# A change to a kernel

A Trainium2 kernel in raw Bass. Each change is traced through the code before it is run; then its result is given, and at the end why.

## The inputs

The reference program's inputs, by name, type and shape:

~~~text
x: float32 [128, 768]
src: int32 [2176]
dst: int32 [2176]
edge_attr_256: float32 [2176, 256]
L0_gnn_Wn: float32 [768, 768]
L0_gnn_bn: float32 [768]
L0_gnn_We: float32 [768, 256]
L0_gnn_be: float32 [768]
L0_gnn_W1: float32 [3, 768, 1536]
L0_gnn_b1: float32 [3, 768]
L0_gnn_ln_g: float32 [3, 768]
L0_gnn_ln_b: float32 [3, 768]
L0_gnn_W2: float32 [3, 768, 768]
L0_gnn_b2: float32 [3, 768]
L0_gnn_Wqkv: float32 [2304, 768]
L0_gnn_bqkv: float32 [2304]
L0_gnn_Wo: float32 [768, 768]
L0_gnn_bo: float32 [768]
L1_gnn_W: float32 [64, 64]
L1_gnn_attn_l: float32 [1, 12, 64]
L1_gnn_attn_r: float32 [1, 12, 64]
L1_gnn_W_res: float32 [64, 64]
L2_gnn_W1: float32 [768, 768]
L2_gnn_att_src1: float32 [768]
L2_gnn_att_dst1: float32 [768]
L2_gnn_b1: float32 [768]
L2_gnn_W2: float32 [768, 768]
L2_gnn_att_src2: float32 [768]
L2_gnn_att_dst2: float32 [768]
L2_gnn_b2: float32 [768]
L3_gnn_W1: float32 [768, 1024]
L3_gnn_a_src1: float32 [4, 256]
L3_gnn_a_dst1: float32 [4, 256]
L3_gnn_b1: float32 [1024]
L3_gnn_g1: float32 [1024]
L3_gnn_be1: float32 [1024]
L3_gnn_Wr1: float32 [768, 1024]
L3_gnn_br1: float32 [1024]
L3_gnn_W2: float32 [1024, 768]
L3_gnn_a_src2: float32 [1, 768]
L3_gnn_a_dst2: float32 [1, 768]
L3_gnn_b2: float32 [768]
L3_gnn_g2: float32 [768]
L3_gnn_be2: float32 [768]
L3_gnn_Wr2: float32 [1024, 768]
L3_gnn_br2: float32 [768]
~~~

## The kernel

This version passes the check below. Parts that the changes do not touch are left out, as marked.

~~~python
import concourse.bass as bass
from concourse import mybir
from contextlib import ExitStack
F32 = mybir.dt.float32
BF16 = mybir.dt.bfloat16
F32R = mybir.dt.float32r
I32 = mybir.dt.int32
ALU = mybir.AluOpType
ACT = mybir.ActivationFunctionType
AX = mybir.AxisListType
P = 128
D = 768
DE = 256
E = 2176
EC = E // P
KC = D // P
HALF = D // 2
HC = 3
LAYERS = 3
H0, DH = 8, 96
# ... lines 21 to 30 left out
U_WN, U_WE, U_LAYER, U_Q, U_K, U_V, U_WO, U_C1, U_C2 = 0, 3, 9, 36, 39, 42, 45, 48, 51
U_G1, U_R1, U_G2, U_R2, U_END = 54, 58, 62, 66, 70
# ... lines 33 to 39 left out
def layer_low(l, j):
    if j == REGION - 1:
        return "pool_low", 2 * l + 1
    if j == 1 and l > 0:
        return "pool_low", 2 * l
# ... lines 45 to 51 stand in the diff
    if u in POOL_LOWS:
        return "pool_late_low", POOL_LOWS.index(u) + 1
    return "late_low", [v for v in LATE if v not in POOL_LOWS].index(u) + 1
def high_place(u):
    if U_V <= u < U_V + 3:
        return (u - U_V) * UNIT
    if U_WO <= u < U_WO + 3:
        return (3 + u - U_WO) * UNIT
    if U_G1 <= u < U_R1:
        return (REGION + u - U_G1) * UNIT
    if U_G2 <= u < U_R2:
        return (u - U_G2) * UNIT
# ... lines 64 to 68 left out
ROWS = [
    [("bn", D)] + [("b1", LAYERS * D), ("b2", LAYERS * D)] + [("bo", D), ("c2b", D)],
    [("bqkv", 3 * D), ("g1b", D3), ("g2b", D), ("r2b", D), ("ln2b", D)],
# ... lines 72 to 85 left out
ATT_AT = {"c1": (0, 2 * D), "c2": (2 * D, 2 * D), "g1": (4 * D, 2 * D3), "g2": (4 * D + 2 * D3, 2 * D)}
CONV = {"c1": 0, "c2": 1, "g1": 2, "g2": 4}
CONV_H = {"c1": 0, "c2": 2, "g1": 4, "g2": 6}
W_START, W_WEIGHTS, W_EDGES, W_COUNTS, W_NORM, W_PROB, W_BLOCK, W_COPY, W_B1 = 6, 3, 3, 2, 10, 4, 12, 2, 6
DST = 32
TERMS = {"c1": 1, "c2": 2}
GAIN2_AT = 6 * D + 2 * D3
def gnn_kernel(nc, x_in, src_in, dst_in, edge_in, stream_in, cols_in, rows_in, blk_in, blka_in, att_in, out):
    ctx = ExitStack()
    with ctx:
# ... lines 96 to 98 left out
        def sem(name):
            if name not in sems:
                sems[name] = ctx.enter_context(nc.semaphore(name))
            return sems[name]
# ... lines 103 to 121 left out
        ident = sb("ident", [P, P])
        identb = sb("identb", [P, P], BF16)
# ... lines 124 to 128 left out
        cnt, edge_sum = graph_sum[:, 0:P], graph_sum[:, P:P + DE]
# ... lines 130 to 132 left out
        mask1 = sb("mask1", [P, 4, P], BF16)
# ... lines 134 to 138 left out
        actT = sb("actT", [P, KC, P])
        hidT, (bias_high,) = sb_under("hidT", [P, K3, P], [("bias_high", [P, D3], F32R)])
        norm, (first_high,) = sb_under("norm", [P, D3], [("first_high", [P, K3, P], F32R)])
        h_nat, (bias_low, ones_r) = sb_under("h_nat", [P, D3], [("bias_low", [P, D], F32R), ("ones_r", [P, D3 - D], F32R)])
        edge_sumT = hidT[:, KC:K3, :]
# ... lines 144 to 157 left out
        RG = 2 * H1 * P + 4 * D + 4 * H0 * P - D
        with nc.sbuf_tensor("edge_parts", [P, EC * (2 * P + DE)], F32R) as edge_parts:
            pass
        region, (_, act_parts) = sb_under("region", [P, RG], [
            ("region_head", [P, RG - 6 * D], F32), ("act_parts", [P, 6 * D], F32R)])
        deep_high, deep_low = (act_parts[:, i * D3:(i + 1) * D3].rearrange("p (k n) -> p k n", k=K3) for i in (1, 2))
        assert 3 * D3 <= 4 * D
        agg_high, agg_low, hid_high, hid_low, act_high, act_low = (
            act_parts[:, i * D:(i + 1) * D].rearrange("p (k n) -> p k n", k=KC) for i in range(6))
        act_highs = [act_high if l else first_high for l in range(LAYERS)]
        def part(at, n):
            return region[:, at:at + n]
# ... lines 170 to 176 left out
        rows_f, rows_r = part(TAIL, sum(ROW_COLS)), part(TAIL + sum(ROW_COLS), sum(ROW_COLS))
        colf = part(TAIL + 2 * sum(ROW_COLS), P)
        assert TAIL + 2 * sum(ROW_COLS) + P <= RG
        junk = [nodes[:, 0:HALF], nodes[:, HALF:D]]
        w_l = part(0, H1 * P).rearrange("p (h n) -> p h n", h=H1)
        w_r = part(H1 * P, H1 * P).rearrange("p (h n) -> p h n", h=H1)
        A0 = 2 * H1 * P
        q_nat, k_nat, v_nat = (part(A0 + i * D, D) for i in range(3))
        qT, kT, prob, probT = (part(A0 + 3 * D + i * H0 * P, H0 * P).rearrange("p (h n) -> p h n", h=H0)
                               for i in range(4))
        e12 = part(A0, H1 * P).rearrange("p (h n) -> p h n", h=H1)
        alphaT12 = part(A0 + H1 * P, H1 * P).rearrange("p (h n) -> p h n", h=H1)
        e4, diag4, alphaT4 = (part(i * 4 * P, 4 * P).rearrange("p (h n) -> p h n", h=4) for i in range(3))
        V0 = 12 * P
        att = {"c1": att_c1[:, :], "c2": pair[:, :, :].rearrange("p a n -> p (a n)")[:, 0:2 * D],
               "g1": part(V0, 2 * D3), "g2": part(V0 + 2 * D3, 2 * D)}
        gain2 = part(V0 + 2 * D3 + 2 * D, D)
        assert V0 + 2 * D3 + 3 * D <= RG - 6 * D + D3
        watt = {n: sb("watt_" + n, [P, KC, DST + 1]) for n in ("c1", "c2")}
# ... lines 196 to 198 left out
        bank = [ctx.enter_context(nc.psum_tensor(f"bank{i}", [P, 512], F32)) for i in range(8)]
        A, T, G = bank[0:4], bank[4:6], bank[6:8]
        NB = [G[0], G[1], A[0], A[1]]
        head_sum = [G[0], G[1], T[0]]
        QUAD = 4 * O1
        hidden_banks = [A[0:2] if l % 2 == 0 else G for l in range(LAYERS)]
        spare_banks = [G if l % 2 == 0 else A[0:2] for l in range(LAYERS)]
# ... lines 206 to 210 left out
        def _(sp):
# ... lines 212 to 262 left out
            for l in range(LAYERS - 1):
# ... lines 264 to 266 left out
                if l == 0:
                    load_vectors("c1")
# ... lines 269 to 272 left out
            for u in range(U_Q, U_V):
                layer_read(LAYERS - 1, u % REGION)
                load(unit_index(u), place(u), u % REGION)
            load_vectors("c2")
            sp.wait_ge(sem("hidden_proj"), 2 * LAYERS)
            for u in range(U_C1, U_C2):
                sp.wait_ge(sem(f"weights{u % REGION}_in"), 16 * (U_Q // REGION + (1 if u % REGION < PRELUDE else 0)))
                load(unit_index(u), place(u), u % REGION)
            for u in range(U_V, U_V + 3):
# ... lines 282 to 284 left out
            for u in range(U_C2, U_C2 + 3):
                follow(u)
            sp.wait_ge(sem("q_proj"), 2)
            for u in range(U_WO, U_WO + 3):
                follow(u)
            sp.wait_ge(sem("v_proj"), 2)
            for u in (*range(U_G1, U_G1 + 3), *range(U_G1 + 6, U_G1 + REGION)):
                follow(u)
            sp.wait_ge(sem("out_proj"), 2)
            for u in range(U_G1 + 3, U_G1 + 6):
# ... lines 295 to 307 left out
            for u in range(U_G1 + REGION, U_R2 + 1):
# ... lines 309 to 315 left out
        def _(pool):
# ... lines 317 to 324 left out
            for n in ("c1", "c2"):
# ... lines 326 to 332 left out
            def reciprocal_deviation(n):
                pool.wait_ge(sem("ln_var"), n + 1)
                pool.tensor_tensor(rstd[:, :], mv[:, 1:2], mhalf[:, :], ALU.pow).then_inc(sem("ln_rstd"), 1)
            def subtract_high(l, j):
                u = slice(j * UNIT, (j + 1) * UNIT)
                pool.wait_ge(sem("weight_high"), REGION * l + (j + 1))
                pool.tensor_tensor(lows_r[:, u], ring[:, u], highs_r[:, u].bitcast(F32), ALU.subtract
                                   ).then_inc(sem("pool_low"), 1)
            for l in range(LAYERS):
                reciprocal_deviation(l)
# ... lines 343 to 355 stand in the diff
        def _(pe):
            def keep_warm(bank_, n):
                for _ in range(n):
                    pe.matmul(bank_[:, :], warm[:, 0:P], warm[:, :], start=True, stop=True)
            def arrived(u, j):
                pe.wait_ge(sem(f"weights{j}_in"), 16 * (u // REGION + (1 if j < PRELUDE else 0)))
            def add_row(dst, name, at, n, start=False, stop=True, open_group=False):
                g, off = ROW_AT[name]
                b = ROW_BASE[g]
                return pe.matmul(dst[:, 0:n], ones3[b:b + 3, :], row3[b:b + 3, bass.ds(at + off, n)],
                                 start=start, stop=stop, skip_group_check=open_group)
            def first_rows(banks, name, at, w, stop=False):
                for half in range(2):
                    add_row(banks[half], name, at + half * w, w, start=True, stop=stop)
            def products(u0, bank_, lhsT, chunks, half, w, ks, ready=None, stop=False):
                for k in ks:
                    b = (half * chunks + k) * w
                    u = u0 + b // UNIT
                    if b % UNIT == 0 or k == ks[0]:
                        arrived(u, u % REGION)
                    if ready is not None:
                        ready(k)
# ... lines 378 to 381 left out
            def project(u0, banks, lhsT, chunks, done, row=None, at=0, more=None, w=HALF, ready=None):
                for half in range(2):
                    mm = products(u0, banks[half], lhsT, chunks, half, w, range(chunks),
                                  ready if half == 0 else None, stop=row is None)
                    if row is not None:
                        mm = add_row(banks[half], row, at + half * w, w)
                    mm.then_inc(sem(done), 1)
                    if more is not None:
                        more(half)
# ... lines 391 to 393 left out
            def late_products(u0, bank_, parts_, chunks, half, w, passes=("high", "low"), ready=None, ks=None,
                              stop=False, after_rows=False):
                high, low = parts_
                ks = range(chunks) if ks is None else ks
                for which in passes:
                    for k in ks:
                        b = (half * chunks + k) * w
                        u = u0 + b // UNIT
                        wh, wl = late_rounded(u, b % UNIT, w), place(u) + b % UNIT
                        if ready is not None:
                            ready(which, k)
                        if which == "high":
                            if (b % UNIT == 0 or k == ks[0]) and u in LATE:
                                pe.wait_ge(sem(low_signal(u)[0]), low_signal(u)[1])
                            elif b % UNIT == 0 or k == ks[0]:
                                layer_unit(LAYERS, u % REGION)
                            pe.matmul(bank_[:, 0:w], high[:, k, :], wh,
                                      start=(k == 0 and not after_rows), stop=False)
                            mm = pe.matmul(bank_[:, 0:w], high[:, k, :], rounded(wl, w), start=False, stop=False)
                        else:
                            mm = pe.matmul(bank_[:, 0:w], low[:, k, :], wh, start=False,
                                           stop=(stop and k == chunks - 1))
                return mm
            def late_project(u0, banks, parts_, done, row=None, at=0, ready=None, more=None):
                for half in range(2):
                    mm = late_products(u0, banks[half], parts_, KC, half, HALF, ready=ready if half == 0 else None,
                                       stop=row is None, after_rows=row is None)
                    if row is not None:
                        mm = add_row(banks[half], row, at + half * HALF, HALF)
                    mm.then_inc(sem(done), 1)
                    if more is not None:
                        more(half)
# ... lines 426 to 431 left out
            def halves_of_actT(n):
                def ready(k):
                    if k % HC == 0:
                        pe.wait_ge(sem("actT"), n + k // HC)
                return ready
            def transposes(src, banks, done, per=HC, n=KC):
                for c in range(n):
                    mm = pe.transpose(banks[c // per][:, (c % per) * P:(c % per + 1) * P],
# ... lines 440 to 468 left out
            pe.wait_ge(sem("ident"), 1)
# ... lines 470 to 494 left out
            pe.transpose(G[1][:, 0:P], cnt, ident[:, :]).then_inc(sem("graph_T"), 1)
            pe.transpose(G[0][:, 0:P], edge_sum[:, 0:P], ident[:, :])
            pe.transpose(G[0][:, P:2 * P], edge_sum[:, P:2 * P], ident[:, :]).then_inc(sem("graph_T"), 1)
# ... lines 498 to 516 left out
            def high_products(l, bank_, b0, xs, opens=False):
                for k, (high, _, ready, _) in enumerate(xs):
                    b = b0 + k * HALF
                    ready()
                    if b % UNIT == 0 or k == 0:
                        layer_unit(l, b // UNIT)
                    pe.matmul(bank_[:, 0:HALF], high, highs_r[:, b:b + HALF],
                              start=opens and k == 0, stop=True, skip_group_check=True)
                    mm = pe.matmul(bank_[:, 0:HALF], high, lows_r[:, b:b + HALF],
                                   start=False, stop=True, skip_group_check=True)
                return mm
            def low_products(bank_, b0, xs, ks):
                for k in ks:
                    _, low, _, ready = xs[k]
                    b = b0 + k * HALF
                    ready()
                    mm = pe.matmul(bank_[:, 0:HALF], low, highs_r[:, b:b + HALF],
                                   start=False, stop=True, skip_group_check=True)
                return mm
            def after(*waits):
                def ready():
                    for name, value in waits:
                        pe.wait_ge(sem(name), value)
                return ready
            def layer(l):
                xs = [(act_highs[l][:, k, :], act_low[:, k, :],
                       after(*([("act_high", 2 * l + (1 + k // HC))] if k % HC == 0 else [])),
                       after(*([("act_low", 2 * l + (1 + k // HC))] if k % HC == 0 else []))) for k in range(KC)]
# ... lines 545 to 547 left out
                for half in range(2):
                    b0 = half * 2 * KC * HALF
                    high_products(l, hidden_banks[l][half], b0, xs, opens=l == 0).then_inc(sem("hidden_read"), 1)
                    if l == 0:
                        pe.wait_ge(sem("rows_ready"), 48)
                        add_row(hidden_banks[l][half], "b1", half * HALF, HALF, open_group=True)
                    low_products(hidden_banks[l][half], b0, xs, range(2 * KC)).then_inc(sem("hidden_proj"), 1)
                first_rows(A[2:4], "b2", l * D, HALF, stop=True)
                if l + 1 < LAYERS:
                    first_rows(spare_banks[l], "b1", (l + 1) * D, HALF, stop=True)
                keep_warm(T[0], W_NORM - (5 if l + 1 < LAYERS else 3))
                for c in range(KC):
# ... lines 560 to 563 left out
                    if c < 2 and l + 1 < LAYERS:
                        mm = pe.matmul(chunk_bank[l][c], norm[:, c * P:(c + 1) * P], ident[:, :],
                                       start=False, stop=True, skip_group_check=True)
                    else:
                        mm = pe.transpose(chunk_bank[l][c], norm[:, c * P:(c + 1) * P], ident[:, :])
# ... lines 569 to 581 left out
            for half in range(2):
                if half == 1:
                    first_rows(A[0:2], "bqkv", 0, HALF)
                pe.wait_ge(sem("nodes"), 2 * LAYERS + half + 1)
                for c in range(HC):
                    cc = half * HC + c
                    mm = pe.transpose(T[half][:, c * P:(c + 1) * P], nodes[:, cc * P:(cc + 1) * P], ident[:, :])
                mm.then_inc(sem("actT_psum"), 1)
# ... lines 590 to 609 stand in the diff
                for h in range(4 * b, 4 * b + 4):
# ... lines 611 to 628 stand in the diff
                mm.then_inc(sem("attn_psum"), 1)
            for half in range(2):
                pe.wait_ge(sem("attended"), half + 1)
                for c in range(HC):
                    cc = half * HC + c
                    mm = pe.transpose(G[half][:, c * P:(c + 1) * P], norm[:, cc * P:(cc + 1) * P], ident[:, :])
                mm.then_inc(sem("attnT_psum"), 1)
            late_project(U_WO, A[2:4], (hid_high, hid_low), "out_proj", ready=
                         lambda which, k: pe.wait_ge(sem("attnT_" + which), k // HC + 1) if k % HC == 0 else None)
            def x_transposes(n):
                banks, filled = (G, A[2]) if n == 2 else (T, A[0] if n == 1 else G[0])
                if n == 2:
                    first_rows(T, "g1b", 0, 512, stop=True)
                keep_warm(filled, W_BLOCK + (2, 5, 0)[n])
                for half in range(2):
                    pe.wait_ge(sem("x_ready"), 2 * n + half + 1)
                    for c in range(HC):
                        cc = half * HC + c
                        mm = pe.transpose(banks[half][:, c * P:(c + 1) * P], x[:, cc * P:(cc + 1) * P], ident[:, :])
                    mm.then_inc(sem("actT_psum"), 1)
                keep_warm(filled, W_COPY)
            x_transposes(0)
            pe.wait_ge(sem("actT"), 6)
# ... lines 652 to 654 left out
            EB = [G[0], G[1], T[0]]
            for b in range(3):
                pe.matmul(EB[b][:, :], identb[:, :], mask1[:, :, :].rearrange("p h n -> p (h n)"),
                          start=True, stop=True)
                for h in range(4 * b, 4 * b + 4):
                    o = EB[b][:, (h % 4) * P:(h % 4 + 1) * P]
                    pe.matmul(o, w_l[:, h, :], actT[:, h // 2, :], start=False, stop=True, skip_group_check=True)
                    mm = pe.matmul(o, actT[:, h // 2, :], w_r[:, h, :], start=False, stop=True,
                                   skip_group_check=True)
                mm.then_inc(sem("b1_logits"), 1)
            for c in range(KC):
                mm = pe.matmul(A[c // HC][:, (c % HC) * P:(c % HC + 1) * P], actT[:, c, :], bd[:, 0:P],
# ... lines 667 to 669 left out
            for c in range(KC):
                pe.matmul(A[2 + c // 4][:, (c % 4) * P:(c % 4 + 1) * P], actT[:, c, :], bd[:, P:2 * P],
                          start=True, stop=True)
            AB = [A[0], A[1], T[1]]
            def head_transposes_back(b):
                pe.wait_ge(sem("ft"), min(b, 1) + 1)
                pe.wait_ge(sem("b1_weighted"), 4 * b + 4)
                for h in range(4 * b, 4 * b + 4):
                    mm = pe.transpose(AB[b][:, (h % 4) * P:(h % 4 + 1) * P], e12[:, h, :], ident[:, :])
                mm.then_inc(sem("b1_alphaT_psum"), 1)
            def aggregate_heads(b):
                pe.wait_ge(*((sem("b1_alphaT"), b) if b else (sem("b1_first_alphaT"), 1)))
                for h in range(4 * b, 4 * b + 4):
                    mm = pe.matmul(head_sum[b][:, (h % 4) * O1:(h % 4 + 1) * O1], alphaT12[:, h, :],
                                   h_nat[:, h * O1:(h + 1) * O1], start=True, stop=True)
# ... lines 685 to 687 left out
            keep_warm(T[1], 1)
            aggregate_heads(0)
            keep_warm(T[1], 1)
# ... lines 691 to 693 left out
            def terms(lhsT, name, ready=None):
                pe.wait_ge(sem(name + "_watt"), 1)
                for k in range(KC):
                    if ready is not None:
                        ready(k)
                    mm = pe.matmul(G[1][0:DST + 1, 0:P], watt[name][:, k, :], lhsT[:, k, :],
                                   start=(k == 0), stop=(k == KC - 1))
                mm.then_inc(sem("conv_terms"), 1)
            def logits(eb, heads, name):
                pe.wait_ge(sem("masks"), 2)
                pe.matmul(eb[:, 0:heads * P], identb[:, :], mask2[:, 0:heads, :].rearrange("p h n -> p (h n)"),
# ... lines 705 to 717 left out
            def convolve(u0, banks, lhsT, name):
                products(u0, banks[0], lhsT, KC, 0, HALF, range(KC), stop=True).then_inc(sem(name + "_proj"), 1)
# ... lines 720 to 722 left out
                products(u0, banks[1], lhsT, KC, 1, HALF, [KC - 1], stop=True).then_inc(sem(name + "_proj"), 1)
                pe.wait_ge(sem("conv_alphaT"), CONV[name] + 1)
            x_transposes(1)
            pe.wait_ge(sem("actT"), 8)
            terms(actT, "c1")
            convolve(U_C1, A[0:2], actT, "c1")
            for c in range(KC):
                if c % HC == 0:
                    pe.wait_ge(sem("conv_h"), CONV_H["c1"] + c // HC + 1)
# ... lines 732 to 737 left out
            for half in range(2):
                pe.wait_ge(sem("conv_h"), CONV_H["c2"] + half + 1)
                pe.matmul(A[half][:, 0:HALF], alphaT4[:, 0, :], h_nat[:, half * HALF:(half + 1) * HALF],
                          start=True, stop=False)
                add_row(A[half], "c2b", half * HALF, HALF).then_inc(sem("c2_agg"), 1)
# ... lines 743 to 773 left out
            late_products(U_G1, A[0], (act_high, act_low), KC, 0, 512, stop=True, ready=lambda which, k: pe.wait_ge(
# ... lines 775 to 777 left out
            late_products(U_G1, A[1], (act_high, act_low), KC, 1, 512, ["low"], stop=True).then_inc(sem("g1_proj"), 1)
            pe.wait_ge(sem("actT"), 10)
# ... lines 780 to 829 left out
            second_residual(1, ["low"]).then_inc(sem("r2_proj"), 1)
        @block.scalar
        def _(act):
            def copy_actT(n, banks=T):
                for half in range(2):
                    act.wait_ge(sem("actT_psum"), n + half + 1)
                    act.copy(actT[:, half * HC:(half + 1) * HC, :].rearrange("p k n -> p (k n)"),
                             banks[half][:, 0:HALF]).then_inc(sem("actT"), 1)
            def high_part(l, j):
                act.wait_ge(sem(f"weights{j}_in"), 16 * l + (32 if j < PRELUDE else 16))
                u = slice(j * UNIT, (j + 1) * UNIT)
                act.copy(highs_r[:, u], ring[:, u]).then_inc(sem("weight_high"), 1)
# ... lines 842 to 848 left out
            act.copy(ones_r[:, 0:P], onesf[:, :]).then_inc(sem("ones_r"), 1)
            copy_actT(0)
            act.wait_ge(sem("node_bias_in"), 32)
            act.copy(bias_high[0:1, 0:D], node_bias).then_inc(sem("bias_high"), 1)
            def feature_high(i):
                k = slice(EDGE_CUTS[i], EDGE_CUTS[i + 1])
                act.wait_ge(sem(f"edges{i}_in"), 16)
                act.copy(src_edge[:, k, P:P + DE], features[:, k, :]).then_inc(sem("features_high"), 1)
            def copy_nodes(half):
                act.wait_ge(sem("node_proj"), half + 1)
                act.copy(nodes[:, half * HALF:(half + 1) * HALF], A[half][:, 0:HALF]).then_inc(sem("nodes"), 1)
            def node_high(l, half):
                s = slice(half * HC, (half + 1) * HC)
                act.wait_ge(sem("actT_psum"), 2 * l + (3 + half))
                act.copy(act_highs[l][:, s, :].rearrange("p k n -> p (k n)"), T[half][:, 0:HALF]
                         ).then_inc(sem("act_high"), 1)
            def aggregate_high(l, half):
                s = slice(half * HC, (half + 1) * HC)
                act.wait_ge(sem("agg_full"), 2 * l + (half + 1))
                act.copy(agg_high[:, s, :].rearrange("p k n -> p (k n)"),
# ... lines 869 to 878 left out
            act.copy(graph_sum[:, :], A[2][:, 0:P + DE]).then_inc(sem("edge_sum"), 1)
            high_part(0, 1)
            act.wait_ge(sem("graph_T"), 2)
            act.copy(edge_sumT.rearrange("p k n -> p (k n)"), G[0][:, 0:2 * P]).then_inc(sem("edge_sumT"), 1)
            act.wait_ge(sem("wlr_psum"), 1)
            act.copy(degB[:, :], A[3][:, 0:P]).then_inc(sem("degB"), 1)
            act.copy(wlr[:, :], A[3][:, P:P + 2 * H1]).then_inc(sem("wlr"), 1)
            def layer(l):
# ... lines 887 to 902 left out
                for dst, done in ((hid_high, "hid_high"), (hidT, "hid_full")):
                    for c in range(KC):
                        act.wait_ge(sem("hidT_psum"), KC * l + (c + 1 if c < 2 else 4 if c < 4 else 6))
                        act.activation(dst[:, c, :], chunk_bank[l][c], ACT.Relu,
# ... lines 907 to 914 left out
            def high_copies(n, banks, dst, src_ready, done):
                for half in range(2):
                    act.wait_ge(sem(src_ready), n + half + 1)
                    act.copy(dst[:, half * HC:(half + 1) * HC, :].rearrange("p k n -> p (k n)"),
                             banks[half][:, 0:HALF]).then_inc(sem(done), 1)
            def late_high(u):
                act.wait_ge(sem(f"weights{u % REGION}_in"), 16 * (u // REGION + (1 if u % REGION < PRELUDE else 0)))
                act.copy(late_rounded(u, 0, UNIT), ring[:, place(u):place(u) + UNIT]
                         ).then_inc(sem("late_high"), 1)
            high_copies(2 * LAYERS + 2, T, act_high, "actT_psum", "act_high")
            copy_actT(2 * LAYERS + 2)
# ... lines 926 to 955 stand in the diff
                    s = slice(q * O1, (q + 1) * O1)
                    act.copy(w[s, 1 - q:H1:2, :], warm[s, 0:P].unsqueeze(1).broadcast_to([O1, H1 // 2, P])
                             ).then_inc(sem("w_lr"), 1)
                    act.copy(w[s, q:H1:2, :],
                             wlr[s, i * H1 + q:(i + 1) * H1:2].unsqueeze(2).broadcast_to([O1, H1 // 2, P])
                             ).then_inc(sem("w_lr"), 1)
            copy_actT(2 * LAYERS + 4)
            EB = [G[0], G[1], T[0]]
# ... lines 964 to 968 left out
            def copy_ft(b):
                act.wait_ge(sem("ft_psum"), b + 1)
                act.copy(h_nat[:, b * HALF:(b + 1) * HALF], A[b][:, 0:HALF]).then_inc(sem("ft"), 1)
# ... lines 972 to 983 left out
            def copy_alphas(b):
                act.wait_ge(sem("b1_alphaT_psum"), b + 1)
                act.copy(alphaT12[:, 4 * b:4 * b + 4, :].rearrange("p h n -> p (h n)"), AB[b][:, :]
# ... lines 987 to 999 left out
            for u in range(U_G1, U_G1 + 2):
                late_high(u)
            def copy_h(banks, w, half, name):
                act.wait_ge(sem(name + "_proj"), half + 1)
                act.copy(h_nat[:, half * w:(half + 1) * w], banks[half][:, 0:w]).then_inc(sem("conv_h"), 1)
            def raw_logits(heads, name):
                act.wait_ge(sem("conv_logits"), CONV[name] + 1)
                for h in range(heads):
                    if name in watt:
                        ins = act.copy(e4[:, h, :], G[0][:, h * P:(h + 1) * P])
                    else:
                        ins = act.activation(e4[:, h, :], G[0][:, h * P:(h + 1) * P], ACT.Identity,
# ... lines 1012 to 1018 left out
            def copy_alphaT(heads, name):
                act.wait_ge(sem("conv_alphaT_psum"), CONV[name] + 1)
                act.copy(alphaT4[:, 0:heads, :].rearrange("p h n -> p (h n)"), G[1][:, 0:heads * P]
                         ).then_inc(sem("conv_alphaT"), 1)
            copy_actT(2 * LAYERS + 6)
            late_high(U_G1 + 2)
            copy_h(A[0:2], HALF, 0, "c1")
            raw_logits(1, "c1")
            exponentials(1, "c1")
            copy_alphaT(1, "c1")
            copy_h(A[0:2], HALF, 1, "c1")
            for c in range(HC):
                act.wait_ge(sem("c1_agg"), HC)
                act.activation(hidT[:, c, :], T[0][:, c * P:(c + 1) * P], ACT.Relu,
                               bias=cols[:, COL_C1B + c:COL_C1B + c + 1]).then_inc(sem("c1_outT_a"), 1)
            late_high(U_G1 + 3)
            late_high(U_R2 + 1)
            copy_h(A[2:4], HALF, 0, "c2")
            raw_logits(1, "c2")
            exponentials(1, "c2")
# ... lines 1039 to 1084 left out
        def _(v):
# ... lines 1086 to 1088 left out
                ins.then_inc(sem("vector_step"), 1)
                v.wait_ge(sem("vector_step"), done[0])
            v.wait_ge(sem("iotas"), 2)
            v.tensor_scalar(ident[:, :], iota_i[:, 0:P], 0.0, None, ALU.is_equal).then_inc(sem("ident"), 1)
# ... lines 1093 to 1146 left out
            def node_low(l, half):
                v.wait_ge(sem("act_high"), 2 * l + (1 + half))
                v.tensor_tensor(half_of(act_low, half), T[half][:, 0:HALF],
                                half_of(act_highs[l], half).bitcast(F32),
                                ALU.subtract).then_inc(sem("act_low"), 1)
# ... lines 1152 to 1167 left out
            v.tensor_copy(cntT[:, :], G[1][:, 0:P]).then_inc(sem("cntT"), 1)
# ... lines 1169 to 1174 left out
            def layer(l):
# ... lines 1176 to 1205 left out
                for half in range(2):
                    v.wait_ge(sem("hid_full"), KC * l + HC * (half + 1))
                    v.tensor_tensor(half_of(hid_low, half), half_of(hidT, half),
# ... lines 1209 to 1220 left out
            def weigh(name, u0, blocks=range(2 * KC)):
                v.wait_ge(sem(name + "_att_in"), 16)
                for b in blocks:
                    half, k = b // KC, b % KC
                    u = u0 + b * HALF // UNIT
                    if b * HALF % UNIT == 0 or b == blocks[0]:
                        v.wait_ge(sem(f"weights{u % REGION}_in"),
                                  16 * (u // REGION + (1 if u % REGION < PRELUDE else 0)))
                    at = place(u) + b * HALF % UNIT
                    for i in range(2):
                        v.tensor_tensor_reduce(junk_of_two(), ring[:, at:at + HALF],
                                               att[name][:, i * D + half * HALF:i * D + (half + 1) * HALF], 1.0, 0.0,
                                               ALU.mult, ALU.add, wpart[:, i, half, k:k + 1]
                                               ).then_inc(sem("weighed"), 1)
                        weighed[0] += 1
                v.wait_ge(sem("weighed"), weighed[0])
                if blocks[-1] != 2 * KC - 1:
                    return
                v.wait_ge(sem("rows_zero"), 4)
                v.tensor_tensor(watt[name][:, :, 0:DST + 1:DST].rearrange("p k i -> p i k"), wpart[:, :, 0, :],
                                wpart[:, :, 1, :], ALU.add).then_inc(sem(name + "_watt"), 1)
                v.wait_ge(sem(name + "_watt"), 1)
            low_part(LAYERS, 2)
            v.wait_ge(sem("actT"), 4)
            low_copies(2 * LAYERS, T, act_high, act_low, "act_high", "act_low")
# ... lines 1246 to 1248 left out
            def scaled_q(half):
                v.wait_ge(sem("q_proj"), half + 1)
                v.tensor_scalar(q_nat[:, half * HALF:(half + 1) * HALF], A[half][:, 0:HALF], DH ** -0.5, None,
                                ALU.mult).then_inc(sem("q_nat"), 1)
            def late_low(u):
                v.wait_ge(sem("late_high"), LATE.index(u) + 1)
                v.tensor_tensor(rounded(place(u), UNIT), ring[:, place(u):place(u) + UNIT],
                                late_rounded(u, 0, UNIT).bitcast(F32), ALU.subtract
                                ).then_inc(sem("late_low"), 1)
            weigh("c1", U_C1, range(4))
            scaled_q(0)
            weigh("c1", U_C1, range(4, KC))
            scaled_q(1)
# ... lines 1262 to 1270 stand in the diff
                step(v.tensor_reduce(small[:, 16 + 4 * b:20 + 4 * b], sc, AX.X, ALU.max))
                v.tensor_tensor(prob[:, 4 * b:4 * b + 4, :], sc,
                                small[:, 16 + 4 * b:20 + 4 * b].unsqueeze(2).broadcast_to([P, 4, P]),
                                ALU.subtract).then_inc(sem("score_shift"), 1)
            for b in range(2):
# ... lines 1276 to 1287 stand in the diff
                                A[b][:, 0:HALF].rearrange("p (h n) -> p h n", h=4),
                                small[:, 32 + 4 * b:36 + 4 * b].unsqueeze(2).broadcast_to([P, 4, DH]),
                                ALU.mult).then_inc(sem("attended"), 1)
            def block_end(banks, name, n, weighed_between=()):
                for half in range(2):
                    v.wait_ge(sem(name), half + 1)
                    s = slice(half * HALF, (half + 1) * HALF)
                    step(v.tensor_tensor(x[:, s], banks[half][:, 0:HALF], x[:, s], ALU.add))
                    half_stats(half, x[:, s], D)
                    if half == 0 and weighed_between:
                        weigh("c2", U_C2, weighed_between)
                row_stats(n)
# ... lines 1300 to 1305 stand in the diff
            for i in range(2):
# ... lines 1307 to 1316 stand in the diff
                v.tensor_reduce(small[:, 16 + 4 * b:20 + 4 * b], e12[:, 4 * b:4 * b + 4, :], AX.X, ALU.max,
                                negate=True).then_inc(sem("b1_max"), 1)
            def head_sums(b):
                v.wait_ge(sem("b1_exp"), b + 1)
                for h in range(4 * b, 4 * b + 4):
                    v.tensor_tensor_reduce(e12[:, h, :], e12[:, h, :], cnt, 1.0, 0.0, ALU.mult, ALU.add,
                                           small[:, 32 + h:33 + h]).then_inc(sem("b1_weighted"), 1)
            head_maximum(0)
            step(v.tensor_tensor(cnt_self[:, :], cnt, ident[:, :], ALU.add))
            edge_mask(mask2, cnt_self[:, :])
# ... lines 1327 to 1356 left out
            late_low(U_G1)
            late_low(U_G1 + 1)
            def attention(heads, name, guard, in_logits=(), in_exponentials=(), weighed_in_logits=(),
                          under_logits=None):
                if name in watt:
                    v.wait_ge(sem("rows_one"), 2)
                    v.wait_ge(sem("conv_terms"), TERMS[name])
                    step(v.tensor_copy(pair_r[0:1, :], G[1][0:1, 0:P]))
                    ins = v.tensor_copy(pair_l[DST:DST + 1, :], G[1][DST:DST + 1, 0:P])
                elif heads == 1:
                    ins = v.tensor_scalar(diag4[:, 0, :], ident[:, :], small[:, 0:1], None, ALU.mult)
                else:
                    ins = v.tensor_tensor(diag4[:, :, :], ident[:, :].unsqueeze(1).broadcast_to([P, heads, P]),
                                          small[:, 0:heads].unsqueeze(2).broadcast_to([P, heads, P]), ALU.mult)
                ins.then_inc(sem("conv_diag"), 1)
                for u in in_logits:
                    late_low(u)
                if weighed_in_logits:
                    weigh("c2", U_C2, weighed_in_logits)
                if under_logits is not None:
                    under_logits()
                v.wait_ge(sem("conv_raw"), CONV[name] + 1)
                e = e4[:, 0:heads, :]
                step(leaky(e))
                v.tensor_reduce(small[:, 8:8 + heads], e, AX.X, ALU.max, negate=True).then_inc(sem("conv_max"), 1)
                for u in in_exponentials:
                    late_low(u)
                v.wait_ge(sem("conv_exp"), CONV[name] + 1)
                for h in range(heads):
                    ins = v.tensor_tensor_reduce(e4[:, h, :], e4[:, h, :], cnt_self[:, :], 1.0, 0.0, ALU.mult,
                                                 ALU.add, small[:, 12 + h:13 + h])
                    done[0] += 1
                    ins.then_inc(sem("vector_step"), 1)
                v.wait_ge(sem("vector_step"), done[0])
                if guard:
                    step(v.tensor_scalar(small[:, 12:12 + heads], small[:, 12:12 + heads], 1e-16, None, ALU.add))
                step(v.reciprocal(small[:, 16:16 + heads], small[:, 12:12 + heads]))
                for h in range(heads):
                    ins = v.tensor_scalar(e4[:, h, :], e4[:, h, :], small[:, 16 + h:17 + h], None, ALU.mult)
                ins.then_inc(sem("conv_alpha"), 1)
            def terms_of(heads, name, w, halves=range(2)):
                v.wait_ge(sem(name + "_att_in"), 16)
                o = 2 * w // heads if heads > 1 else w
                for half in halves:
                    v.wait_ge(sem("conv_h"), CONV_H[name] + half + 1)
                    for i in range(2):
                        for h in range(w // o):
                            at = half * (w // o) + h
                            v.tensor_tensor_reduce(junk_of_two()[:, 0:o], h_nat[:, at * o:(at + 1) * o],
                                                   att[name][:, 2 * w * i + at * o:2 * w * i + (at + 1) * o],
                                                   1.0, 0.0, ALU.mult, ALU.add,
                                                   small[:, i * heads + at:i * heads + at + 1] if heads > 1 else
                                                   small[:, 20 + 2 * half + i:21 + 2 * half + i]
                                                   ).then_inc(sem("weighed"), 1)
                            weighed[0] += 1
# ... lines 1412 to 1419 stand in the diff
                v.tensor_scalar(hidT[:, cc, :], T[1][:, c * P:(c + 1) * P],
                                cols[:, COL_C1B + cc:COL_C1B + cc + 1], 0.0, ALU.add, ALU.max
                                ).then_inc(sem("c1_outT_b"), 1)
            attention(1, "c2", False, in_logits=(U_G1 + 3, U_R2 + 1))
            late_low(U_R2 + 2)
            block_end(A[0:2], "c2_agg", LAYERS + 2)
            v.wait_ge(sem("x_ready"), 6)
            v.wait_ge(sem("actT"), 10)
            low_copies(2 * LAYERS + 2, G, act_high, act_low, "act_high", "act_low")
            late_low(U_R2 + 3)
            def pair_diagonals(p):
                h = 2 * p
                v.tensor_tensor(diag4[:, h:h + 2, :], ident[:, :].unsqueeze(1).broadcast_to([P, 2, P]),
# ... lines 1433 to 1446 left out
                    ins.then_inc(sem("vector_step"), 1)
                v.wait_ge(sem("vector_step"), done[0])
# ... lines 1449 to 1456 left out
            late_low(U_G2)
# ... lines 1458 to 1463 left out
            for half in range(2):
                v.wait_ge(sem("g1_agg"), half + 1)
                half_stats(half, T[half][:, :], D3)
                if half == 0:
                    late_low(U_G2 + 1)
# ... lines 1469 to 1471 left out
            def deep_sum(dst, c):
                return v.scalar_tensor_tensor(dst, A[2 + c // 4][:, (c % 4) * P:(c % 4 + 1) * P],
                                              cols[:, COL_R1B + c:COL_R1B + c + 1], hidT[:, c, :], ALU.add, ALU.add)
# ... lines 1475 to 1488 left out
            late_low(U_R2)
            terms_of(1, "g2", HALF)
            attention(1, "g2", True)
# ... lines 1492 to 1564 left out
~~~

## The check

Each version is built for the chip and then run in the instruction-level simulator with its race detector on. The run must end, and the outputs must be finite and agree with the reference within bounds. A version can fail by a data race, a semaphore race, a deadlock, NaN or inf, wrong values, a read of memory that it has not written, or a refusal by the build. The simulator fills memory that was never written with NaN and refuses most reads of bytes that still belong to an earlier tile.

## Change 1, to the kernel above

~~~diff
--- before.py
+++ after.py
@@ -45,7 +45,7 @@
     order = [0, 1, 2] if l == 0 else [0, 2]
     order += [3, 4, 5, 6, 7]
     return "weight_low", (7 * l + 1 if l else 0) + order.index(j) + 1
-POOL_LOWS = [U_G2 + 2, U_G2 + 3]
+POOL_LOWS = [U_WO + 2, U_G2 + 2, U_G2 + 3]
 LATE = [*range(U_V, U_V + 3), *range(U_WO, U_WO + 3), *range(U_G1, U_R1), *range(U_R2 + 1, U_END),
         *range(U_G2, U_R2), U_R2]
 def low_signal(u):
@@ -343,13 +343,16 @@
                 subtract_high(l, REGION - 1)
                 pool.wait_ge(sem("hid_low"), 2 * (l + 1))
                 subtract_high(l + 1, 1)
-            for n in range(LAYERS, LAYERS + 4):
-                reciprocal_deviation(n)
-            for u in POOL_LOWS:
+            def subtract_late(u):
                 pool.wait_ge(sem("late_high"), LATE.index(u) + 1)
                 pool.tensor_tensor(rounded(place(u), UNIT), ring[:, place(u):place(u) + UNIT],
                                    late_rounded(u, 0, UNIT).bitcast(F32), ALU.subtract
                                    ).then_inc(sem("pool_late_low"), 1)
+            subtract_late(U_WO + 2)
+            for n in range(LAYERS, LAYERS + 4):
+                reciprocal_deviation(n)
+            for u in range(U_G2 + 2, U_G2 + 4):
+                subtract_late(u)
             for n in range(LAYERS + 4, LAYERS + 6):
                 reciprocal_deviation(n)
         @block.tensor
@@ -590,20 +593,32 @@
             late_project(U_Q, A[0:2], (act_high, act_low), "q_proj", ready=
                          lambda which, k: pe.wait_ge(sem("act_" + which), 2 * LAYERS + k // HC + 1)
                          if k % HC == 0 else None)
-            project(U_K, A[2:4], actT, KC, "k_proj", "bqkv", D, ready=halves_of_actT(3))
             def head_transposes(src, banks, done):
                 for h in range(H0):
                     mm = pe.transpose(banks[h // 4][0:DH, (h % 4) * P:(h % 4 + 1) * P],
                                       src[:, h * DH:(h + 1) * DH], ident[:, :])
                     if h % 4 == 3:
                         mm.then_inc(sem(done), 1)
-            def between(half):
+            def transposed_q(half):
                 if half == 0:
                     pe.wait_ge(sem("q_nat"), 2)
                     head_transposes(q_nat, T, "qT_psum")
-                    pe.wait_ge(sem("k_nat"), 2)
-                    head_transposes(k_nat, A[0:2], "kT_psum")
-            late_project(U_V, G, (act_high, act_low), "v_proj", "bqkv", 2 * D, more=between)
+            project(U_K, A[2:4], actT, KC, "k_proj", "bqkv", D, ready=halves_of_actT(3), more=transposed_q)
+            def values(half, passes, ks=None):
+                return late_products(U_V, G[half], (act_high, act_low), KC, half, HALF, passes, ks=ks)
+            def value_row(half):
+                add_row(G[half], "bqkv", 2 * D + half * HALF, HALF).then_inc(sem("v_proj"), 1)
+            def prob_transposes(b):
+                pe.wait_ge(sem("prob"), b + 1)
+                for h in range(4 * b, 4 * b + 4):
+                    mm = pe.transpose(T[b][:, (h % 4) * P:(h % 4 + 1) * P], prob[:, h, :], ident[:, :])
+                mm.then_inc(sem("probT_psum"), 1)
+            values(0, ["high"], range(HC))
+            pe.wait_ge(sem("k_nat"), 2)
+            head_transposes(k_nat, A[0:2], "kT_psum")
+            values(0, ["high"], range(HC, KC))
+            values(0, ["low"])
+            value_row(0)
             for b in range(2):
                 pe.wait_ge(sem("qT"), b + 1)
                 pe.wait_ge(sem("kT"), b + 1)
@@ -611,18 +626,16 @@
                     mm = pe.matmul(A[2 + b][:, (h % 4) * P:(h % 4 + 1) * P], qT[0:DH, h, :], kT[0:DH, h, :],
                                    start=True, stop=True)
                 mm.then_inc(sem("scores"), 1)
-            pe.wait_ge(sem("v_nat"), 2)
-            for b in range(2):
-                keep_warm(G[0], 2 * W_PROB if b == 0 else W_PROB // 2)
-                pe.wait_ge(sem("prob"), b + 1)
-                for h in range(4 * b, 4 * b + 4):
-                    mm = pe.transpose(T[b][:, (h % 4) * P:(h % 4 + 1) * P], prob[:, h, :], ident[:, :])
-                mm.then_inc(sem("probT_psum"), 1)
-                if b == 0:
-                    pe.wait_ge(sem("score_shift"), 2)
-                    first_rows(A[2:4], "bo", 0, HALF)
+            values(1, ["high"])
+            prob_transposes(0)
+            values(1, ["low"])
+            value_row(1)
+            prob_transposes(1)
+            pe.wait_ge(sem("score_shift"), 2)
+            first_rows(A[2:4], "bo", 0, HALF)
             for b in range(2):
                 pe.wait_ge(sem("probT"), b + 1)
+                pe.wait_ge(sem("v_nat"), b + 1)
                 for h in range(4 * b, 4 * b + 4):
                     mm = pe.matmul(A[b][:, (h % 4) * DH:(h % 4 + 1) * DH], probT[:, h, :],
                                    v_nat[:, h * DH:(h + 1) * DH], start=True, stop=True)
@@ -926,30 +939,38 @@
             act.wait_ge(sem("q_proj"), 2)
             for u in range(U_V, U_V + 3):
                 late_high(u)
-            for half in range(2):
+            def copy_k(half):
                 act.wait_ge(sem("k_proj"), half + 1)
                 act.copy(k_nat[:, half * HALF:(half + 1) * HALF], A[2 + half][:, 0:HALF]).then_inc(sem("k_nat"), 1)
-            for u in range(U_WO, U_WO + 3):
-                late_high(u)
-            for b in range(2):
-                act.wait_ge(sem("qT_psum"), b + 1)
-                act.copy(qT[0:DH, 4 * b:4 * b + 4, :].rearrange("p h n -> p (h n)"), T[b][0:DH, :]
-                         ).then_inc(sem("qT"), 1)
-            for b in range(2):
-                act.wait_ge(sem("kT_psum"), b + 1)
-                act.copy(kT[0:DH, 4 * b:4 * b + 4, :].rearrange("p h n -> p (h n)"), A[b][0:DH, :]
-                         ).then_inc(sem("kT"), 1)
-            for half in range(2):
+            def copy_v(half):
                 act.wait_ge(sem("v_proj"), half + 1)
                 act.copy(v_nat[:, half * HALF:(half + 1) * HALF], G[half][:, 0:HALF]).then_inc(sem("v_nat"), 1)
-            for b in range(2):
+            def copy_heads(dst, banks, name):
+                for b in range(2):
+                    act.wait_ge(sem(name + "_psum"), b + 1)
+                    act.copy(dst[0:DH, 4 * b:4 * b + 4, :].rearrange("p h n -> p (h n)"), banks[b][0:DH, :]
+                             ).then_inc(sem(name), 1)
+            def exponential(b):
                 act.wait_ge(sem("score_shift"), b + 1)
                 pb = prob[:, 4 * b:4 * b + 4, :].rearrange("p h n -> p (h n)")
                 act.activation(pb, pb, ACT.Exp).then_inc(sem("prob"), 1)
-            act.wait_ge(sem("probT_psum"), 1)
-            act.copy(probT[:, 0:4, :].rearrange("p h n -> p (h n)"), T[0][:, :]).then_inc(sem("probT"), 1)
-            act.wait_ge(sem("probT_psum"), 2)
-            act.copy(probT[:, 4:8, :].rearrange("p h n -> p (h n)"), T[1][:, :]).then_inc(sem("probT"), 1)
+            def copy_prob(b):
+                act.wait_ge(sem("probT_psum"), b + 1)
+                act.copy(probT[:, 4 * b:4 * b + 4, :].rearrange("p h n -> p (h n)"), T[b][:, :]
+                         ).then_inc(sem("probT"), 1)
+            copy_k(0)
+            copy_heads(qT, T, "qT")
+            copy_k(1)
+            late_high(U_WO)
+            copy_heads(kT, A[0:2], "kT")
+            late_high(U_WO + 1)
+            copy_v(0)
+            late_high(U_WO + 2)
+            exponential(0)
+            exponential(1)
+            copy_prob(0)
+            copy_v(1)
+            copy_prob(1)
             high_copies(0, G, hid_high, "attnT_psum", "attnT_high")
             for i, w in enumerate((w_l, w_r)):
                 for q in range(2):
@@ -1262,9 +1283,8 @@
             weigh("c1", U_C1, range(KC, KC + 1))
             for u in range(U_V, U_V + 3):
                 late_low(u)
-            weigh("c1", U_C1, range(KC + 1, 2 * KC))
-            for u in range(U_WO, U_WO + 2):
-                late_low(u)
+            weigh("c1", U_C1, range(KC + 1, KC + 4))
+            late_low(U_WO)
             for b in range(2):
                 v.wait_ge(sem("scores"), b + 1)
                 sc = A[2 + b][:, :].rearrange("p (h n) -> p h n", h=4)
@@ -1276,12 +1296,10 @@
                 v.wait_ge(sem("prob"), b + 1)
                 step(v.tensor_reduce(small[:, 24 + 4 * b:28 + 4 * b], prob[:, 4 * b:4 * b + 4, :], AX.X, ALU.add))
             step(v.reciprocal(small[:, 32:40], small[:, 24:32]))
-            late_low(U_WO + 2)
-            v.tensor_copy(identb[:, :], ident[:, :]).then_inc(sem("identb"), 1)
+            late_low(U_WO + 1)
             def edge_mask(m, edges):
                 v.tensor_scalar(m[:, :, :], edges.unsqueeze(1).broadcast_to([P, 4, P]), 0.5, MASKED,
                                 ALU.is_lt, ALU.mult).then_inc(sem("masks"), 1)
-            edge_mask(mask1, cnt)
             for b in range(2):
                 v.wait_ge(sem("attn_psum"), b + 1)
                 v.tensor_tensor(norm[:, b * HALF:(b + 1) * HALF].rearrange("p (h n) -> p h n", h=4),
@@ -1300,6 +1318,8 @@
                 for half in range(2):
                     s = slice(half * HALF, (half + 1) * HALF)
                     normalise(x[:, s], x[:, s]).then_inc(sem("x_ready"), 1)
+            v.tensor_copy(identb[:, :], ident[:, :]).then_inc(sem("identb"), 1)
+            edge_mask(mask1, cnt)
             low_copies(0, G, hid_high, hid_low, "attnT_high", "attnT_low")
             v.wait_ge(sem("blk_in"), 16)
             v.wait_ge(sem("bd_zero"), 1)
@@ -1307,10 +1327,10 @@
                 for q in range(2):
                     v.tensor_copy(bd[q * O1:(q + 1) * O1, i * P + q * O1:i * P + (q + 1) * O1],
                                   blk[q * O1:(q + 1) * O1, i * O1:(i + 1) * O1]).then_inc(sem("bd"), 1)
-            weigh("c2", U_C2, range(1))
-            block_end(A[2:4], "out_proj", LAYERS, range(1, 3))
+            weigh("c1", U_C1, range(KC + 4, 2 * KC))
+            block_end(A[2:4], "out_proj", LAYERS, range(0, 2))
             v.wait_ge(sem("x_ready"), 2)
-            weigh("c2", U_C2, range(3, 7))
+            weigh("c2", U_C2, range(2, 6))
             def head_maximum(b):
                 v.wait_ge(sem("b1_raw"), b + 1)
                 step(leaky(e12[:, 4 * b:4 * b + 4, :]))
@@ -1412,8 +1432,8 @@
                 v.wait_ge(sem("weighed"), weighed[0])
                 if heads == 1:
                     step(v.tensor_tensor(small[:, 0:2], small[:, 20:22], small[:, 22:24], ALU.add))
-            attention(1, "c1", False, in_logits=(U_G1 + 2,), weighed_in_logits=range(7, 9))
-            weigh("c2", U_C2, range(9, 2 * KC))
+            attention(1, "c1", False, in_logits=(U_G1 + 2,), weighed_in_logits=range(6, 8))
+            weigh("c2", U_C2, range(8, 2 * KC))
             for c in range(HC):
                 cc = HC + c
                 v.wait_ge(sem("c1_agg"), KC)
~~~

### Trace

1. The hunks, in order.
 - `POOL_LOWS` gains `U_WO + 2`; `low_signal` numbers shift.
 - Pool: `subtract_late`; the WO+2 subtraction goes ahead of the later deviations (`late_high`, `pool_late_low`).
 - PE: q transposes (banks T) move between the K halves. V is cut into `values`/`value_row` (banks G). The k transposes (A[0:2]) stand inside V half 0, the scores (A[2:4]) come before V half 1, and the first prob transposes (T) stand inside V half 1. `keep_warm(G[0], ...)` goes, and the `v_nat` wait moves to the aggregation.
 - Act: the copies are reordered to match, through `copy_k`, `copy_heads`, `copy_v`, `exponential`, `copy_prob`.
 - Vector: c1 weighing split at KC+4; `late_low` of WO reduced to two units.
 - Vector: `identb` and `mask1` move after attention; c2 weighing ranges shift.

2. `low_signal` counts. U_WO=45, U_G2=62. `POOL_LOWS.index(u)+1` gives 1 for unit 47, 2 for 64, 3 for 65, and Pool issues them in that order. The Vector list without them starts 42, 43, 44, 45, 46, 54, so unit 46 waits for `late_low` 5. Vector issues V's three, then `late_low(U_WO)`, `late_low(U_WO + 1)`, then U_G1, so the numbers match. `LATE.index(47)+1` is 6, and Act's sixth `late_high` is `late_high(U_WO + 2)`. The counts agree.

3. Does Pool stall a deviation that is needed earlier? `reciprocal_deviation(3)` serves the block end after `out_proj`, and `out_proj` itself needs unit 47. Pool waits for `late_high` 6, which Act gives after `copy_v(0)`, that is after `v_proj` 1; PE reaches that without anything that Pool issues after this wait. No cycle. Both subtraction inputs and the output are in SBUF, which is legal for Pool.

4. q transposes in `more(0)`. PE waits for `q_nat` 2, which Vector gives after `scaled_q(1)`; that needs `q_proj` 2 and the C1 weights, and neither depends on K. T held the node transposes: `halves_of_actT(3)` waits for `actT` 3 and 4 in half 0, and the Q products waited for the `act_high` and `act_low` counts. The T readers are therefore finished. K half 1 then writes A[3], which the transposes do not touch.

5. V half 0, split at k=3. First trip: k=0, b=0, `start` true on G[0], waits for `late_low` 1. k=3: b=1152, still unit 42, `k == ks[0]` repeats the wait, `start` false. k=4: b=1536, unit 43, `late_low` 2. Last: k=5, b=1920. The k transposes in between write A[0:2], different banks, so G[0]'s bits stay; the Trainium skill's PSUM page states that `first_mm` clears only the bank that it writes. A[0:2] was read by `scaled_q`, covered by `q_nat` 2. Then the low pass and `value_row(0)` close the group.

6. Act against PE for a hang. Act: `copy_k(0)` (k_proj 1), the qT copies (qT_psum 1, 2), `copy_k(1)` (k_proj 2), the kT copies, `copy_v(0)` (v_proj 1), two exponentials (score_shift 1, 2), `copy_prob(0)`, `copy_v(1)`, `copy_prob(1)`. PE produces k_proj 1, qT_psum, k_proj 2, kT_psum, v_proj 1, scores, probT_psum 1, v_proj 2, probT_psum 2, in that order. Each wait has an earlier producer; no cycle. Scores overwrite A[2:4] after `k_nat` 2, so the K copies are done.

7. The reordering places V half 1 after the scores. Which bytes do V's operands and the attention buffers use? D=768. The assertion `V0 + 2 * D3 + 3 * D <= RG - 6 * D + D3` with H1=12 and D3=1024 is consistent: 1536+2048+2304=5888. RG = 2·12·128 + 4·768 + 4·8·128 − 768 = 3072+3072+4096−768 = 9472, and 9472−4608+1024 = 5888. `region_head` and `act_parts` lie under `region`, so `act_parts` occupies columns 9472−4608 = 4864 to 9471. Its six parts of 768: `act_high` (i=4) is 7936..8703, `act_low` (i=5) is 8704..9471.

8. Attention buffers: A0 = 3072, so `qT` starts at 3072+2304 = 5376, `kT` at 6400, `prob` at 7424, `probT` at 8448, the last ending at 9471. Heads 0-3 of `prob` are 7424..7935; heads 4-7 are 7936..8447, which are exactly `act_high` chunks 0 to 3. `probT` heads 0-3, 8448..8959, cover `act_high` chunks 4 and 5 and `act_low` chunks 0 and 1.

9. Is anything holding the write back? Vector, b=1: `v.wait_ge(sem("scores"), b + 1)`, a maximum into `small`, then `v.tensor_tensor(prob[:, 4 * b:4 * b + 4, :], ...)` writes 7936..8447. PE increments `scores` to 2 and then issues `values(1, ["high"])`, whose matmuls read `high[:, k, :]` = `act_high` chunks 0..5, k=0 reading 7936..8063. Nothing on Vector between `scores` 2 and that write waits for V: `v_proj` 2 comes after the write and is waited for only by Act and SP. The reads and the write are unordered. In the earlier version both V halves were issued and `v_proj` signalled before any score matmul, so `scores` also covered the V reads; that edge is lost.

10. The low pass repeats it. PE issues `prob_transposes(0)` (probT_psum 1), then `values(1, ["low"])`, reading `act_low` chunk 0 at 8704..8831 and the later chunks. Act's `copy_prob(0)` waits for `probT_psum` 1 and writes 8448..8959. Act does not wait for `v_proj` 2 until after that copy, so these are unordered too. Act's second exponential rewrites `prob` heads 4-7, which can also meet the high pass.

11. Remaining places. c1 blocks run 0-3, 4-5, 6, 7-9, 10-11 and c2 blocks 0-1, 2-5, 6-7, 8-11, each contiguous, with `watt` summed at block 11. c1 finishes before c2 first writes `wpart`. `range(0, 2)` is truthy, so `block_end` runs it. `masks` still rises to 1 for mask1 and 2 for mask2. The per-half `v_nat` wait covers heads 0-3 (columns 0..383) and 4-7. The waits before the first use of `identb` and `mask1` stand at lines 652-654, which are left out.

12. Weighing: the counts, banks and wait order hold, and no operand looks illegal. The overlap of `prob` and `probT` with `act_high` and `act_low` leaves writes by Vector and Act unordered with PE's reads for V half 1, on every schedule. Wrong values could follow, but the unordered accesses are met first, so the forecast is a data race in SBUF.

Verdict before the run: it fails with a data race (chance of passing: 4 in 100).

### Result

The version failed with a data race.

~~~text
RaceCondition: Single-core race (core 0)
WRITE(region) without proper synchronization with prior op READ(act_parts) which is PE instruction #597, but this WRITE is only synchronized with PE instructions through #595.
Prior Instruction I-1117 :  PE Matmult out=[dt.float32@bank7_set:[[512, 128], [1, 384]]] in=[dt.float32r@lows_set+11520:[[13824, 128], [1, 384]], dt.float32r@act_parts_set+3072:[[4608, 128], [1, 128]]] start_tensor_calc=False stop_tensor_calc=False tile_size=(128, 128) tile_position=(0, 0) 
Current Instruction I-2386 : DVE TensorTensor wait:S[vector_step]>=19 out=[dt.float32@region_set+7936:[[9472, 128], [1, 512]]] in=[dt.float32@bank3_set:[[512, 128], [1, 512]], dt.float32@small_set+20:[[64, 128], [1, 4], [0, 128]]] op=AluOpType.subtract  update:S[score_shift]++1
~~~

## Trying a fix

Step 9 found it: the DVE write at `region_set+7936` is `prob` heads 4-7, and PE #597 reads `act_high` chunk 0 at `act_parts_set+3072` into bank7. Score waits cover only #595. One cure: the high pass precedes `scores` 2 and, for step 10, the low pass precedes `probT_psum` 1.

~~~diff
--- before.py
+++ after.py
@@ -627,8 +627,9 @@
                                    start=True, stop=True)
                 mm.then_inc(sem("scores"), 1)
-            values(1, ["high"])
-            prob_transposes(0)
+                if b == 0:
+                    values(1, ["high"])
             values(1, ["low"])
             value_row(1)
+            prob_transposes(0)
             prob_transposes(1)
             pe.wait_ge(sem("score_shift"), 2)
~~~

`scores` 2 now covers every `act_high` read, and `probT_psum` 1 every `act_low` read, so the writes of `prob` heads 4-7 and of `probT` are ordered. Half 0's softmax can still overlap V's high pass, and half 1's its low pass. No count changes; bank7's group stays open while only other banks are written. The main risk is a fault hidden behind this one, in the left-out `follow` waits or the waits for `identb` and `mask1`. Chance of passing: 77 in 100.

The patched version passed the check.

The pass bears out the cause for the printed orders and shows no second fault behind it in the simulator; the patched version was not run on a chip. It cures the overlap hazard at both places. It gives up part of the interleaving: half 1's scores now follow V half 1's high pass, and no probability transposes stand between that half's passes. Act's `copy_prob(0)` is mended too, though no run tested that move alone.

## Why change 1 failed

The deciding rule, from the code's waits and the message: a write on one engine must be ordered, directly or through a chain of waits, after another engine's earlier reads of the same bytes, under whatever name they were read. Before the change, `late_project(U_V, ...)` issued both V halves ahead of the scores, so the `scores` count covered these reads. A chip is exposed as well: the Trainium skill's architecture page calls unsynchronised concurrent access to the same memory a real hazard. Corruption on a chip: not run.

The trace in hindsight. Steps 7 to 10 decided it, and their columns recount correctly. One clause in step 9 is false: "`v_proj` 2 comes after the write". PE reaches `value_row(1)` after `prob` 1, which needs only `score_shift` 1; the b=1 write gives `score_shift` 2, so the two are unordered. The finding stands, since Vector waits for no `v_proj` before that write. Step 10's fault, `copy_prob(0)` over `act_low` chunks 0 and 1, is sound by the code but is not named by the message; the patched version orders it too. Step 11 left the waits at lines 652-654 open; the pass, which keeps the moved `identb` and `mask1`, clears them in the simulator.

To carry over. When matmuls are moved later past a signal, list every buffer that aliases their operands and check that each writer released by that signal, directly or through later signals, is still ordered after the moved reads.
